# A change to a kernel

A Trainium2 kernel in raw Bass. Each change is traced through the code before it is run; then its result is given, and at the end why.

## The inputs

From the reference program:

~~~python
kernel_name = 'mk_seq_postln_d1_jaxref_r8_3d908b'
~~~

The reference program's inputs, by name, type and shape:

~~~text
L0_attn_x: float32 [4, 1024, 128]
L0_attn_ln_w: float32 [128]
L0_attn_ln_b: float32 [128]
L0_attn_W_in: float32 [128, 512]
L0_attn_conv_w: float32 [256, 1, 4]
L0_attn_conv_b: float32 [256]
L0_attn_W_xproj: float32 [256, 136]
L0_attn_W_dt: float32 [8, 256]
L0_attn_b_dt: float32 [256]
L0_attn_A_log: float32 [256, 64]
L0_attn_D: float32 [256]
L0_attn_W_out: float32 [256, 128]
L0_ffn_router_w: float32 [4, 128, 4]
L0_ffn_router_b: float32 [4, 4]
L0_ffn_ln_g: float32 [4, 4, 128]
L0_ffn_ln_b: float32 [4, 4, 128]
L0_ffn_w1: float32 [4, 4, 128, 512]
L0_ffn_b1: float32 [4, 4, 512]
L0_ffn_w2: float32 [4, 4, 512, 128]
L0_ffn_b2: float32 [4, 4, 128]
~~~

## The kernel

This version passes the check below. Parts that the changes do not touch are left out, as marked.

~~~python
from contextlib import ExitStack
import numpy as np
import concourse.bass as bass
from concourse import mybir
B, L, H = 4, 1024, 128
DI, N, R, KC = 256, 64, 8, 4
NL, E, F = 4, 4, 512
P = 128
HALVES = DI // P
BP = B // 2
TC = 64
NC = L // TC
NCH = BP * NC
DB = 128
NBLK = DI // DB
QD = 16
NQ = DB // QD
GD = 64
QPG = GD // QD
# ... lines 20 to 22 left out
SEG = TC + 1
# ... lines 24 to 31 left out
NIT = BP * (L // TT)
ITEMS = 2 * NIT
PARTS = 3
NT = NCH
EPS = 1e-5
GT = 4
NG = NT // GT
def build(nc, x, vecs, chan, taps, a_log, ident, w_in, w_xproj, w_dt, w_out,
          router_w, router_b, ln_g, ln_b, w1, b1, w2, b2, out):
# ... lines 41 to 55 left out
    with ctx:
        def sb(name, shape, dt=fp32):
            return ctx.enter_context(nc.sbuf_tensor(name, shape, dt))
        def sem(name):
            return ctx.enter_context(nc.semaphore(name))
        PS = ctx.enter_context(nc.psum_tensor("PS", [P, 8, 512], fp32))
# ... lines 62 to 66 left out
        rb_s = sb("rb_s", [P, NL * E])
        g_s = sb("g_s", [P, NL * E])
        lb_s = sb("lb_s", [P, NL * E])
        carry = sb("carry", [P, BP, DI])
# ... lines 71 to 74 left out
        arena = sb("arena", [P, ARENA])
# ... lines 76 to 185 left out
        X = take(NT, H)
# ... lines 187 to 195 left out
        rw_s = take(NL, E, H)
# ... lines 197 to 199 left out
        X1 = take(NT, H)
        b2_s = take(NL, E, H)
# ... lines 202 to 215 left out
        comb = take(2, GT * E)
# ... lines 217 to 221 left out
        st_o = take(GT, 6)
        mv_o = take(GT, 2)
        rs_o = take(GT)
        hT = take(2, GT, 512)
        assert at_[0] <= BST_AT
        at_[0] = BST_AT
        xo = take(2, GT, H)
        assert at_[0] <= C_IN_AT
        at_[0] = C_IN_AT
        b1_s = take(NL * E * GT)
        at_[0] = USZ_AT
        xsum_o = take(GT, H)
# ... lines 234 to 244 left out
        o_var = sem("o_var")
        o_rs = sem("o_rs")
# ... lines 247 to 304 left out
        evacuated = sem("evacuated")
        c_spread = sem("c_spread")
        x1_out = sem("x1_out")
        x_in = sem("x_in")
# ... lines 309 to 325 left out
        f_rt = sem("f_rt")
        f_h = sem("f_h")
        f_gelu = sem("f_gelu")
        f_y = sem("f_y")
        f_yb = sem("f_yb")
        f_half = sem("f_half")
        f_scored = sem("f_scored")
        rw_in = sem("rw_in")
        b1_in = sem("b1_in")
        b2_in = sem("b2_in")
        f_weighted = sem("f_weighted")
# ... lines 337 to 342 stand in the diff
        f_xn = sem("f_xn")
        f_lm = sem("f_lm")
        f_cw = sem("f_cw")
        f_cs = sem("f_cs")
        f_x0 = sem("f_x0")
        f_sum = sem("f_sum")
        f_fin = sem("f_fin")
        f_fl = sem("f_fl")
        f_w = [sem(f"f_w{i}") for i in range(2)]
        f_out = [sem(f"f_out{i}") for i in range(2)]
        FIN0, LG0, XH0 = 1, 1, 1
        NB = NCH * NBLK
        CARRIED = NB - BP * NBLK
# ... lines 356 to 361 left out
        FS0, FY0 = NG * E, 2 * NG * E
        P_LINKS = 2
        HIDDEN = (0, 1, 6)
        Y_BANK = (2, 3, 4, 7)
# ... lines 366 to 369 left out
        def run_layers(eng, begin, step):
            def layer(at_layer, following):
                step(at_layer, 0, 0, None, True, None, None)
                with eng.Fori(0, NG // 2 - 1) as g2:
                    for gp in range(2):
                        make = (following, g2) if following else None
                        step(at_layer, g2 * 2 + gp + 1, 1 - gp, None, True, make if gp == 0 else None,
                             make if gp == 1 else None)
                make = (following, E - 1) if following else None
                step(at_layer, NG - 1, 1, following, following is not None, make, make)
            begin((0, 0, 0))
            layer((0, 0, 0), (1, 0, 1))
            with eng.Fori(1, NL // 2) as l2:
                layer((l2 * 2 - 1, l2 - 1, 1), (l2 * 2, l2, 0))
                layer((l2 * 2, l2, 0), (l2 * 2 + 1, l2, 1))
            layer((NL - 1, NL // 2 - 1, 1), None)
        def apart(eng):
            eng.sem_inc(passed, 1)
        def tokens(v, c, pair):
            return v[pair * 2:pair * 2 + 2, bass.ds(c * TC, TC), :].rearrange("b t h -> t b h")
# ... lines 390 to 399 left out
        def run_blocks(eng, emit):
            for b in range(BP * NBLK):
                emit(0, b // NBLK, b % NBLK, False)
            with eng.Fori(1, NC - 1) as c:
                for b in range(BP * NBLK):
                    emit(c, b // NBLK, b % NBLK, False)
            for b in range(BP * NBLK):
                emit(NC - 1, b // NBLK, b % NBLK, b == BP * NBLK - 1)
        def usz_of(m):
            return usz_last if isinstance(m, int) and m == NCH - 1 else usz
        def xres_of(m):
            return xres_last if isinstance(m, int) and m == NCH - 1 else xres
        def await_post(eng, m):
            if isinstance(m, int) and m == NCH - 1:
                eng.wait_ge(post_last, 80)
            else:
                eng.wait_ge(post_in, 80 * m + 80)
        def turned(m, h):
# ... lines 418 to 423 stand in the diff
            return not isinstance(count, int) or count > 0
        @block.sync
        def _(sp):
            def load_x(k):
                it, bb = k // 2, k % 2
                if k > 1:
                    sp.wait_ge(a_xn, k - 1)
                sp.dma_start(xt[bb], x[it // 2 * 2 + bb, it % 2 * TT:(it % 2 + 1) * TT, :]
                             .rearrange("(s p) h -> p s h", p=P)).then_inc(a_x[bb], 16)
            def store_part(k, w):
# ... lines 434 to 473 left out
            def load_post(c, pair, usz, xres, landed):
# ... lines 475 to 479 left out
                sp.dma_start(xres, tokens(x, c, pair)).then_inc(landed, 16)
# ... lines 481 to 527 left out
            def emit(c, pair, kk, last):
                blk = c * BP * NBLK + pair * NBLK + kk
                chunk = c * BP + pair
# ... lines 531 to 542 left out
                if last:
# ... lines 544 to 546 left out
                    sp.dma_start(rw_s, router_w.rearrange("p (l e h) -> p l e h", l=NL, e=E)).then_inc(rw_in, 16)
# ... lines 548 to 558 left out
            sp.wait_ge(carried, CARRIED)
            sp.wait_ge(x1_out, 16 * (NCH - 2))
            stored = lambda lo, hi: x1_d[lo:hi].rearrange("m p h -> p m h")
            sp.dma_start(X[:, 0:GT], stored(0, GT)).then_inc(x_first, 16)
            sp.dma_start(X[:, GT:NCH - 2], stored(GT, NCH - 2)).then_inc(x_in, 16)
            for m in range(NCH - 2, NCH):
                sp.wait_ge(post_done, m + 1)
                sp.dma_start(x1_d[m], x1c).then_inc(x1_out, 16)
            load_weights(1)
            sp.wait_ge(x1_out, 16 * NCH)
            sp.dma_start(X1, stored(0, NCH)).then_inc(x_in, 16)
# ... lines 570 to 583 stand in the diff
        def _(pool):
            for bb in range(2):
                last = nc.gpsimd.memset(xnT[bb][:, 0:KC - 1], 0.0)
            last.then_inc(a_pad, 1)
            nc.gpsimd.memset(carry[:], 0.0).then_inc(zeroed, 1)
            nc.gpsimd.memset(neg_half[:], -0.5).then_inc(zeroed, 1)
            nc.gpsimd.memset(euler[:], float(np.e)).then_inc(zeroed, 1)
            pool.wait_ge(zeroed, 3)
            def rsqrt(rs, asked, answered, count):
                pool.wait_ge(asked, count)
                nc.gpsimd.tensor_tensor(rs, rs, neg_half[:, 0:rs.shape[-1]], ALU.pow).then_inc(answered, 1)
                pool.wait_ge(answered, count)
                apart(pool)
            def chunk_rsqrt(m):
                pool.wait_ge(p_var, m + 1)
                apart(pool)
                nc.gpsimd.tensor_scalar(rs_m, mv_m[:, :, 1], EPS, None, ALU.add).then_inc(p_eps, 1)
# ... lines 601 to 603 left out
            pool.sem_inc(f_x0, 1)
# ... lines 605 to 608 left out
            pool.sem_inc(f_y, FY0)
            pool.sem_inc(f_gelu, 3)
            pool.sem_inc(f_fin, FIN0)
            pool.sem_inc(f_out[0], 64)
            pool.sem_inc(f_out[1], 64)
            for bb in range(2):
                rsqrt(rs_a[:, bb], a_var, a_rs, bb + 1)
# ... lines 616 to 631 left out
            for k in range(ITEMS):
                bb = k % 2
                if k < ITEMS - 2:
                    rsqrt(rs_a[:, bb], a_var, a_rs, k + 3)
# ... lines 636 to 652 left out
            def slots(group, c, pair, kk, G_):
                blk = c * BP * NBLK + pair * NBLK + kk
# ... lines 655 to 661 left out
            def spread_c(c, pair):
                chunk = c * BP + pair
# ... lines 664 to 674 left out
            def emit(c, pair, kk, last):
                blk = c * BP * NBLK + pair * NBLK + kk
                chunk = c * BP + pair
# ... lines 678 to 702 left out
            def stage_scores(n, g, l):
                pool.wait_ge(f_sum, E * n + E)
                pool.wait_ge(f_lm, n + LG0)
                nc.gpsimd.tensor_tensor(scored, X[:, bass.ds(g * GT, GT), :].unsqueeze(2).broadcast_to([P, GT, E, H]),
                                        rw_s[:, bass.ds(l, 1)].broadcast_to([P, GT, E, H]), ALU.mult
                                        ).then_inc(f_scored, 1)
            def stage_bias(n, l, gp):
                pool.wait_ge(f_cw, n + 1)
                pool.wait_ge(f_yb, n + 1)
                nc.gpsimd.tensor_tensor(weighted, b2_s[:, bass.ds(l, 1)].broadcast_to([P, GT, E, H]),
                                        comb[:, gp].rearrange("p (s e) -> p s e", e=E).unsqueeze(3).broadcast_to(
                                            [P, GT, E, H]), ALU.mult).then_inc(f_weighted, 1)
            def begin(first_layer):
                rsqrt(rs_f, f_var, f_rs, 1)
                chunk_rsqrt(NCH - 2)
                pool.wait_ge(arg_ready, NQ * NB)
                pool.wait_ge(x_first, 16)
                pool.wait_ge(rw_in, 16)
                stage_scores(0, 0, 0)
                chunk_rsqrt(NCH - 1)
                rsqrt(rs_f, f_var, f_rs, 2)
                stage_exp(0)
                pool.wait_ge(y_done, NB)
                pool.wait_ge(b2_in, 16)
                stage_bias(0, 0, 0)
                pool.wait_ge(x_in, 16)
            def step(layer, g, gp, new, more, scale, split):
                n = layer[0] * NG + g
# ... lines 731 to 743 stand in the diff
            nc.scalar.activation(al, al, ACT.Exp).then_inc(a_start, 1)
            def take_xnT(k):
                bb = k % 2
                act.wait_ge(a_tp, k + 1)
                if k > 1:
                    act.wait_ge(a_zp, k - 1)
                    if k // 2 % 2:
                        nc.scalar.activation(xnT[bb][:, 0:KC - 1], xnT[bb][:, TT:], ACT.Identity).then_inc(a_halo, 1)
                        act.wait_ge(a_halo, k // 4 * 2 + bb + 1)
                    else:
                        nc.scalar.activation(xnT[bb][:, 0:KC - 1], ident_s[:, 0:KC - 1], ACT.Identity, scale=0.0)
                nc.scalar.activation(xnT[bb][:, KC - 1:], PS[:, 4 * bb, :], ACT.Identity, bias=vecs_s[:, 1:2],
# ... lines 756 to 762 left out
            def first_part_du(k):
                bb = k % 2
                act.wait_ge(a_dut, k + 1)
                nc.scalar.activation(part[bb][0][:, 1, :], PS[:, 4 * bb + 2:4 * bb + 4, :].rearrange("p k d -> p (k d)"),
# ... lines 767 to 772 left out
            for k in range(ITEMS):
# ... lines 774 to 778 left out
                for h in range(HALVES):
                    last = nc.scalar.activation(u_s[bb][:, h], PS[:, 4 * bb + h, :], ACT.Silu,
# ... lines 781 to 783 left out
                nc.scalar.activation(sz_s[bb], PS[:, 4 * bb + 2:4 * bb + 4, :], ACT.Silu).then_inc(a_sz, 1)
# ... lines 785 to 787 left out
                nc.scalar.activation(dtr_s[bb][N:N + R, :], PS[N:N + R, 4 * bb, :], ACT.Identity).then_inc(a_dtr, 1)
# ... lines 789 to 793 left out
                for h in range(HALVES):
                    last = nc.scalar.activation(mag[bb][:, h], PS[:, 4 * bb + 2 + h, :], ACT.Abs,
# ... lines 796 to 806 left out
            def exponent(s, half):
# ... lines 808 to 810 left out
                nc.scalar.activation(seg(dA[:, half])[:, :, 1:],
                                     PS[:, 0:2, :].rearrange("p j (i t) -> p (j i) t", t=TC), ACT.Exp
                                     ).then_inc(exp_done, 1)
            def take_products(group, G_, r):
# ... lines 815 to 817 left out
                nc.scalar.activation(seg(dB[:, G_])[:, :, 1 + 2 * OCT * r:1 + 2 * OCT * (r + 1)],
                                     PS[:, 2:4, :].rearrange("p o (t d) -> p d (o t)", d=GD), ACT.Identity
                                     ).then_inc(evac_done, 1)
            def evacuate(c, pair, kk):
                blk, chunk = c * BP * NBLK + pair * NBLK + kk, c * BP + pair
                act.wait_ge(y_done, blk + 1)
                if kk == 0 and held(chunk):
                    act.wait_ge(post_t, chunk)
                nc.scalar.activation(ysb[:, kk * DB:(kk + 1) * DB], PS[:, 4 + kk, 0:DB], ACT.Identity
                                     ).then_inc(evacuated, 1)
            def carry_state(c, pair, kk):
                act.wait_ge(scan_done, NQ * (c * BP * NBLK + pair * NBLK + kk + 1))
# ... lines 830 to 834 left out
            def emit(c, pair, kk, last):
                blk, chunk = c * BP * NBLK + pair * NBLK + kk, c * BP + pair
                for q in range(NQ):
# ... lines 838 to 845 left out
                    if q == Q_EVACUATE and held(chunk):
                        evacuate(c if pair else c - 1, 1 - pair, kk)
                    if q == Q_CARRY and held(blk) and not (isinstance(c, int) and c == NC - 1 and pair + kk):
# ... lines 849 to 851 left out
                if last:
                    act.wait_ge(f_w[0], F_LOADS)
                    for e in range(E):
                        nc.scalar.activation(w1g[:, e], w1_s[0][:, e], ACT.Identity, scale=g_s[:, e:e + 1]
                                             ).then_inc(f_g, 1)
            exponent(0, 0)
            act.wait_ge(c_stored[0], 16 * NIT)
            for r in range(QPG):
                take_products(0, 0, r)
            first_part_delta(LAST)
# ... lines 862 to 869 stand in the diff
                l, pair, lp = at_layer
                act.wait_ge(f_w[lp], F_LOADS * (pair + 1))
                act.wait_ge(f_wp, E * l)
                apart(act)
                nc.scalar.activation(expert(w1g, e), expert(w1_s[lp], e), ACT.Identity,
                                     scale=g_s[:, bass.ds(l * E + e, 1)]).then_inc(f_g, 1)
            def stage_norm(n, g, gp):
                if held(n):
                    act.wait_ge(f_xhT, n - 1 + XH0)
                act.wait_ge(f_neg, n + 1)
                for s in range(GT):
                    last = nc.scalar.activation(xhs[:, gp, s], X[:, bass.ds(g * GT + s, 1), :].rearrange("p a h -> p (a h)"),
                                                ACT.Identity, bias=nm_f[:, s:s + 1])
                last.then_inc(f_centred, 1)
                act.wait_ge(f_centred, n + 1)
                act.wait_ge(f_rs, n + 1)
                for s in range(GT):
                    last = nc.scalar.activation(xhs[:, gp, s], xhs[:, gp, s], ACT.Identity, scale=rs_f[:, s:s + 1])
                last.then_inc(f_xn, 1)
            def step(layer, g, gp, new, more, scale, split):
                l, pair, lp = layer
                n = l * NG + g
# ... lines 892 to 900 stand in the diff
                    act.wait_ge(f_y, FY0 + E * n + e - 1)
                    for c in range(GT):
                        act.wait_ge(f_h, E * GT * n + GT * e + c + 1)
# ... lines 904 to 910 stand in the diff
            def turn_x(k):
                bb = k % 2
                pe.wait_ge(a_xn, k + 1)
                if k > 1:
                    pe.wait_ge(a_bc, k - 1)
                    pe.wait_ge(a_dtr, k - 1)
                for s in range(4):
                    last = nc.tensor.transpose(PS[:, 4 * bb, s * P:(s + 1) * P], xn[bb][:, s], ident_s[:])
                last.then_inc(a_tp, 1)
            def inner(k, h):
# ... lines 921 to 925 left out
                for t in range(KC):
                    last = nc.tensor.matmul(PS[:, 4 * bb + h, :], wtap[:, t, h * P:(h + 1) * P],
                                            xnT[bb][:, t:t + TT], start=(t == 0), stop=(t == KC - 1))
                last.then_inc(a_xip, 1)
            def gate_of(k):
# ... lines 931 to 933 left out
                for h in range(HALVES):
                    last = nc.tensor.matmul(PS[:, 4 * bb + 2 + h, :], win_s[:, (2 + h) * P:(3 + h) * P], xnT[bb][:, KC - 1:],
                                            start=True, stop=True)
                last.then_inc(a_zp, 1)
            def turn_du(k):
# ... lines 939 to 942 left out
                for t in range(TT // P):
                    for h in range(HALVES):
                        last = nc.tensor.transpose(
                            PS[:, 4 * bb + 2 + t // 2, t % 2 * DI + h * P:t % 2 * DI + (h + 1) * P],
# ... lines 947 to 955 left out
            for k in range(ITEMS):
                bb = k % 2
                pe.wait_ge(a_u, k + 1)
                for h in range(HALVES):
                    last = nc.tensor.matmul(PS[0:N + R, 4 * bb, :], wx_s[:, h, 0:N + R], u_s[bb][:, h],
# ... lines 961 to 966 left out
                for h in range(HALVES):
                    last = nc.tensor.matmul(PS[:, 4 * bb + 2 + h, :], wdt_s[N:N + R, h * P:(h + 1) * P],
# ... lines 969 to 973 left out
                for t in range(TT // P):
                    for h in range(HALVES):
                        last = nc.tensor.matmul(PS[:, 4 * bb + 1, t * N:(t + 1) * N],
# ... lines 977 to 987 left out
            def arguments(c, pair, kk, q):
                s = (c * BP * NBLK + pair * NBLK + kk) * NQ + q
                if q == 0:
                    pe.wait_ge(dl_in[kk], DL_LOADS * (c * BP + pair + 1))
                if held(s):
                    pe.wait_ge(exp_done, s)
                for j in range(2):
                    last = nc.tensor.matmul(PS[:, j, :], Ast[0:ROWS, kk * (DB // GI) + 2 * q + j, :],
# ... lines 996 to 998 left out
            def products(c, pair, kk, G_, r):
                n = ((c * BP * NBLK + pair * NBLK + kk) * 2 + G_) * QPG + r
                if G_ == 0 and r == 0:
                    pe.wait_ge(du_in[kk], DU_LOADS * (c * BP + pair + 1))
                if held(n):
                    pe.wait_ge(evac_done, n)
                for oct_ in range(2 * r, 2 * r + 2):
                    last = nc.tensor.matmul(PS[:, 2 + oct_ % 2, :], Bst[kk][0:ROWS, oct_, :],
# ... lines 1007 to 1009 left out
            def sum_states(c, pair, kk, part):
                blk, chunk = c * BP * NBLK + pair * NBLK + kk, c * BP + pair
# ... lines 1012 to 1017 left out
                for step in range(part * TC // NQ, (part + 1) * TC // NQ):
                    i, j = step // 4, step % 4
                    last = nc.tensor.matmul(PS[32 * j:32 * j + 32, 4 + kk, 0:DB], cd[:, pair, j, 32 * i:32 * i + 32],
# ... lines 1021 to 1039 left out
            def bias_of_first(e):
# ... lines 1041 to 1043 left out
                for c in range(GT):
                    ec = e * GT + c
                    last = nc.tensor.matmul(PS[:, 3, ec:ec + 1], w1_s[0][:, e, c * P:(c + 1) * P],
# ... lines 1047 to 1051 left out
            def emit(c, pair, kk, last):
                chunk = c * BP + pair
# ... lines 1054 to 1076 left out
            for part in range(NQ):
                sum_states(NC - 1, BP - 1, 1, part)
                if part == 1:
                    project(NCH - 2)
            def stage_xh(n, gp):
                pe.wait_ge(f_xn, n + 1)
                for s in range(GT):
                    last = nc.tensor.transpose(PS[:, xh_bank(n), s * P:(s + 1) * P], xhs[:, gp, s], ident_s[:])
                last.then_inc(f_xhT, 1)
            def bias_of_offset(l, pair, lp, n):
                pe.wait_ge(f_w[lp], F_LOADS * (pair + 1))
                pe.wait_ge(f_sum, FS0 + E * n)
                for ec in range(E * GT):
                    e, c = ec // GT, ec % GT
                    last = nc.tensor.matmul(PS[:, Y_BANK[E - 1], ec:ec + 1], w1_s[lp][:, e, c * P:(c + 1) * P],
                                            lb_s[:, bass.ds(l * E + e, 1)], start=True, stop=True)
                last.then_inc(f_bp, 1)
            def first(n, lp, gp, e):
                for c in range(GT):
                    i = E * GT * n + GT * e + c
                    pe.wait_ge(f_gelu, i + (3 if e == c == 0 else 1))
                    for part_w, part_x in ((0, 0), (0, 1), (1, 0)):
                        last = nc.tensor.matmul(PS[:, HIDDEN[(GT * e + c) % 3], :],
                                                w1p[:, lp, part_w, e, c * P:(c + 1) * P],
                                                xhT[:, gp, part_x],
                                                start=(part_w + part_x == 0), stop=(part_w == 1))
                    last.then_inc(f_h, 1)
            def second(n, lp, e):
                pe.wait_ge(f_gelu, E * GT * n + GT * e + GT + 3)
# ... lines 1106 to 1113 stand in the diff
                stage_xh(0, 0)
                pe.wait_ge(p_link, (NCH - 2) * P_LINKS + 1)
                turn(NCH - 1)
                pe.wait_ge(f_bias, 1)
                pe.wait_ge(f_xhTs, 1)
            def step(layer, g, gp, new, more, scale, split):
                l, pair, lp = layer
                n = l * NG + g
                starts = isinstance(g, int) and g == 0
                if starts:
                    pe.wait_ge(f_wp, l * E + 1)
                pe.wait_ge(f_xhTs, n + 1)
                first(n, lp, gp, 0)
                if starts:
                    pe.wait_ge(f_wp, l * E + E)
                if isinstance(n, int) and n == 0:
# ... lines 1130 to 1142 stand in the diff
                if new:
                    pe.wait_ge(f_bias, new[0] + 1)
                second(n, lp, 3)
            run_layers(pe, begin, step)
        @block.vector
        def _(dve):
            def moments(link, links, src, st, mv, rs, tiles, asked):
                for s in range(tiles):
                    last = nc.vector.bn_stats(st[:, s, :], src(s))
                last.then_inc(link, 1)
                dve.wait_ge(link, links + 1)
                apart(dve)
                for s in range(tiles):
                    last = nc.vector.bn_aggr(mv[:, s, :], st[:, s, :])
                last.then_inc(link, 1)
                dve.wait_ge(link, links + 2)
                nc.vector.tensor_scalar(rs, mv[:, :, 1], EPS, None, ALU.add).then_inc(asked, 1)
            def scaled(src, mv, rs, dst, tiles):
                for s in range(tiles):
                    last = nc.vector.tensor_scalar(dst(s), src(s), mv[:, s, 0:1], rs[:, s:s + 1],
                                                   ALU.subtract, ALU.mult)
                return last
            def input_moments(k):
                bb = k % 2
                dve.wait_ge(a_x[bb], 16 * (k // 2 + 1))
                moments(a_link, 2 * k, lambda s: xt[bb][:, s], st_a[:, bb], mv_a[:, bb], rs_a[:, bb], 4, a_var)
# ... lines 1169 to 1174 left out
            def steps(k):
# ... lines 1176 to 1181 left out
                nc.vector.tensor_tensor(dd[bb][:, 0], lg[bb], rl[bb], ALU.add).then_inc(a_delta, 1)
                dve.wait_ge(a_delta, k + 1)
                nc.vector.tensor_tensor(dd[bb][:, 1], dd[bb][:, 0], u_s[bb], ALU.mult).then_inc(a_du, 1)
            def remainder(k):
# ... lines 1186 to 1189 left out
                nc.vector.tensor_tensor(rest[bb][:, 1], PS[:, 4 * bb + 2:4 * bb + 4, :].rearrange("p k d -> p (k d)"),
# ... lines 1191 to 1197 left out
            for t in range(KC):
                nc.vector.tensor_tensor(wtap[:, t], win_s[:, 0:DI], taps_s[:, t], ALU.mult).then_inc(a_wtap, 1)
            dve.wait_ge(a_start, 1)
            nc.vector.tensor_scalar(al, al, -1.0, None, ALU.mult).then_inc(a_parts, 1)
# ... lines 1202 to 1208 left out
            for h in range(HALVES):
                nc.vector.tensor_scalar(diag_s[:, h], ident_s[:], chan_s[:, h, KC + 2:KC + 3], None, ALU.mult
                                        ).then_inc(diag_done, 1)
            for k in range(ITEMS):
# ... lines 1213 to 1222 left out
                for h in range(HALVES):
                    last = nc.vector.tensor_scalar(rl[bb][:, h], PS[:, 4 * bb + 2 + h, :], chan_s[:, h, KC + 1:KC + 2],
                                                   0.0, ALU.add, ALU.max)
# ... lines 1226 to 1229 left out
                nc.vector.tensor_copy(bc_t[bb][0:N], PS[0:N, 4 * bb, :]).then_inc(a_bc, 1)
                dve.wait_ge(a_mag, 2 * k + 2)
                nc.vector.tensor_scalar(one_p[bb], mag[bb], 1.0, None, ALU.add).then_inc(a_onep, 1)
# ... lines 1233 to 1239 left out
                nc.vector.tensor_copy(b_part[bb][0][:, :, bb, :], by_tile(PS[:, 4 * bb + 1, 0:4 * N])).then_inc(a_bhi, 1)
                dve.wait_ge(a_bhi, k + 1)
                nc.vector.tensor_tensor(b_rest[bb], by_tile(PS[:, 4 * bb + 1, 0:4 * N]), b_part[bb][0][:, :, bb, :],
# ... lines 1243 to 1249 left out
            def gate(m):
                dve.wait_ge(post_t, m + 1)
                for h in range(HALVES):
                    last = nc.vector.tensor_tensor(by_step(G[:, h]), by_step(turned(m, h)),
                                                   by_token(usz_of(m)[:, 1, h]), ALU.mult)
                last.then_inc(g_done, 1)
            def add_residual(m):
                await_post(dve, m)
                dve.wait_ge(out_ready, m + 1)
                nc.vector.scalar_tensor_tensor(xres_of(m), xres_of(m), 2.0, projected(m), ALU.mult, ALU.add
# ... lines 1260 to 1272 left out
            def emit(c, pair, kk, last):
                blk, chunk = c * BP * NBLK + pair * NBLK + kk, c * BP + pair
                for q in range(NQ):
# ... lines 1276 to 1280 left out
                    if q == 0 and held(blk - 1):
                        dve.wait_ge(y_done, blk - 1)
                        dve.wait_ge(carried, min(blk - 1, CARRIED) if isinstance(blk, int) else blk - 1)
# ... lines 1284 to 1286 left out
                    lo = (q % QPG) * QD * SEG
                    nc.vector.tensor_tensor_scan(hb[kk][:, q * QD * SEG:(q + 1) * QD * SEG], dA[:, q % 2],
                                                 dB[:, G_, lo:lo + QD * SEG], 0.0, ALU.mult, ALU.add
# ... lines 1290 to 1326 left out
            nc.vector.memset(order, 0.0).then_inc(f_sum, FS0)
            dve.wait_ge(f_sum, FS0)
            def keep(m):
                dve.wait_ge(y_done, NB - 1)
                dve.wait_ge(post_done, m + 1)
                nc.vector.tensor_copy(X[:, m], x1c).then_inc(f_last, 1)
            F_LINKS = 10
            def at(v, g, s):
                return v[:, bass.ds(g * GT + s, 1), :].rearrange("p a h -> p (a h)")
            def scaled_apart(src, mv, rs, dst, tiles):
                for s in range(tiles):
                    last = nc.vector.scalar_tensor_tensor(dst(s), src(s), mv[:, s, 0:1],
                                                          rs[:, s:s + 1].broadcast_to([P, H]),
                                                          ALU.subtract, ALU.mult)
                return last
            def stage_moments(n, g):
                dve.wait_ge(f_sum, E * n + E)
                if held(n):
                    dve.wait_ge(f_xn, n)
                moments(f_moments, n * 2, lambda s: at(X, g, s), st_f, mv_f, rs_f, GT, f_var)
                nc.vector.tensor_scalar(nm_f, mv_f[:, :, 0], -1.0, None, ALU.mult).then_inc(f_neg, 1)
            def each(v):
                return v.unsqueeze(2).broadcast_to([P, GT, E])
            def stage_scores(n, l):
                dve.wait_ge(f_scored, n + 1)
                dve.wait_ge(f_rt, n + LG0)
                nc.vector.reduce_sum(lgt, scored, AX.X).then_inc(f_lm, 1)
                dve.wait_ge(f_lm, n + 1 + LG0)
                nc.vector.tensor_tensor(lgt, lgt, rb_s[:, bass.ds(l * E, E)].unsqueeze(1).broadcast_to([P, GT, E]),
                                        ALU.add).then_inc(f_link, 1)
                dve.wait_ge(f_link, n * F_LINKS + 1)
                nc.vector.reduce_max(mx, lgt, AX.X).then_inc(f_link, 1)
                dve.wait_ge(f_link, n * F_LINKS + 2)
                nc.vector.tensor_tensor(lgt, lgt, each(mx), ALU.subtract).then_inc(f_lg, 1)
            def stage_router(n, gp):
                dve.wait_ge(f_rt, n + 1 + LG0)
                nc.vector.reduce_sum(sm, ex, AX.X).then_inc(f_link, 1)
# ... lines 1364 to 1366 left out
                nc.vector.tensor_tensor(pr, ex, each(sm), ALU.mult).then_inc(f_link, 1)
# ... lines 1368 to 1378 left out
                nc.vector.reduce_sum(rank, order.rearrange("p s j e -> p s e j"), AX.X).then_inc(f_link, 1)
                dve.wait_ge(f_link, n * F_LINKS + 7)
                nc.vector.scalar_tensor_tensor(selp, rank, 2.0, pr, ALU.is_lt, ALU.mult).then_inc(f_link, 1)
                dve.wait_ge(f_link, n * F_LINKS + 8)
                nc.vector.reduce_sum(sm, selp, AX.X).then_inc(f_link, 1)
# ... lines 1384 to 1386 left out
                cw = comb[:, gp].rearrange("p (s e) -> p s e", e=E)
                nc.vector.tensor_tensor(cw, selp, each(sm), ALU.mult).then_inc(f_cw, 1)
                dve.wait_ge(f_cw, n + 1)
                nc.vector.reduce_sum(csum[:, gp], cw, AX.X).then_inc(f_cs, 1)
            def sum_bias(n):
                dve.wait_ge(f_weighted, n + 1)
                dve.wait_ge(f_x0, n + 1)
                nc.vector.tensor_tensor(weighted[:, :, 0:2], weighted[:, :, 0:2], weighted[:, :, 2:4], ALU.add
                                        ).then_inc(f_half, 1)
                dve.wait_ge(f_half, n + 1)
                nc.vector.tensor_tensor(bias2, weighted[:, :, 0], weighted[:, :, 1], ALU.add).then_inc(f_yb, 1)
            def start_sum(n, g, gp):
                dve.wait_ge(f_yb, n + 2)
                dve.wait_ge(f_cs, n + 1)
                for s in range(GT):
                    last = nc.vector.scalar_tensor_tensor(at(X, g, s), at(X, g, s), csum[:, gp, s:s + 1],
                                                          bias2[:, s], ALU.mult, ALU.add)
                last.then_inc(f_x0, 1)
            def add_expert(n, g, gp, e):
                dve.wait_ge(f_y, FY0 + E * n + e + 1)
                dve.wait_ge(f_x0, n + 2)
                dve.wait_ge(f_sum, FS0 + E * n + e)
                for s in range(GT):
                    last = nc.vector.scalar_tensor_tensor(at(X, g, s), PS[:, Y_BANK[e], s * P:(s + 1) * P],
                                                          comb[:, gp, s * E + e:s * E + e + 1], at(X, g, s),
                                                          ALU.mult, ALU.add)
                last.then_inc(f_sum, 1)
            def split_xh(n, gp):
                dve.wait_ge(f_xhT, n + 1 + XH0)
                nc.vector.tensor_copy(xhT[:, gp, 0], PS[:, xh_bank(n), :]).then_inc(f_xhu, 1)
                dve.wait_ge(f_xhu, n + 1)
                nc.vector.tensor_tensor(xhT[:, gp, 1], PS[:, xh_bank(n), :], xhT[:, gp, 0].bitcast(fp32), ALU.subtract).then_inc(f_xhTs, 1)
            def add_bias(l, lp, first=False):
                dve.wait_ge(b1_in, 16)
                dve.wait_ge(f_bp, l + 1)
# ... lines 1422 to 1438 stand in the diff
                upper_w1(0, 0)
                dve.wait_ge(y_done, NB - 1)
                add_bias(0, 0, True)
                dve.wait_ge(x_first, 16)
                stage_moments(0, 0)
                lower_w1(0, 0)
                add_residual(NCH - 2)
                chunk_stats(NCH - 2)
                chunk_aggregate(NCH - 2)
                split_xh(0, 0)
                gate(NCH - 1)
                chunk_norm(NCH - 2)
                keep(NCH - 2)
                stage_scores(0, 0)
                add_residual(NCH - 1)
                chunk_stats(NCH - 1)
                chunk_aggregate(NCH - 1)
                dve.wait_ge(x_in, 16)
                stage_moments(1, 1)
                stage_router(0, 0)
                chunk_norm(NCH - 1)
                keep(NCH - 1)
                sum_bias(0)
            def step(layer, g, gp, new, more, scale, split):
                l, pair, lp = layer
                n = l * NG + g
                next_l, _, next_lp = new or layer
# ... lines 1466 to 1490 stand in the diff
           L0_attn_W_dt, L0_attn_b_dt, L0_attn_A_log, L0_attn_D, L0_attn_W_out, L0_ffn_router_w, L0_ffn_router_b,
           L0_ffn_ln_g, L0_ffn_ln_b, L0_ffn_w1, L0_ffn_b1, L0_ffn_w2, L0_ffn_b2):
    import concourse.bacc as bacc
    from concourse.bass_utils import run_bass_kernel_spmd
    f = lambda v: np.asarray(v)
    halves = lambda v: f(v).reshape(HALVES, P).T[:, :, None]
    wx = f(L0_attn_W_xproj)
    data = {
        "x": f(L0_attn_x),
        "vecs": np.stack([f(L0_attn_ln_w), f(L0_attn_ln_b)], 1),
# ... lines 1501 to 1506 left out
        "router_w": np.concatenate([f(L0_ffn_router_w).transpose(0, 2, 1).reshape(1, NL * E * H)] * P, 0),
        "router_b": np.concatenate([f(L0_ffn_router_b).reshape(1, NL * E)] * P, 0),
        "ln_g": f(L0_ffn_ln_g).reshape(NL * E, H).T,
        "ln_b": f(L0_ffn_ln_b).reshape(NL * E, H).T,
        "w1": f(L0_ffn_w1),
        "b1": f(L0_ffn_b1).reshape(NL * E * GT, P).T,
        "w2": f(L0_ffn_w2),
        "b2": np.concatenate([f(L0_ffn_b2).reshape(1, NL * E * H)] * P, 0),
# ... lines 1515 to 1525 left out
~~~

## The check

Each version is built for the chip and then run in the instruction-level simulator with its race detector on. The run must end, and the outputs must be finite and agree with the reference within bounds. A version can fail by a data race, a semaphore race, a deadlock, NaN or inf, wrong values, a read of memory that it has not written, or a refusal by the build. The simulator fills memory that was never written with NaN and refuses most reads of bytes that still belong to an earlier tile.

## Change 1, to the kernel above

~~~diff
--- before.py
+++ after.py
@@ -337,6 +337,7 @@
         f_last = sem("f_last")
         f_xhu = sem("f_xhu")
         f_upper = sem("f_upper")
+        y_first = sem("y_first")
         f_neg = sem("f_neg")
         f_centred = sem("f_centred")
         f_wp = sem("f_wp")
@@ -418,6 +419,9 @@
             return PS[:, 7, P + h * P:2 * P + h * P] if isinstance(m, int) and m == NCH - 1 else PS[:, 6, h * P:(h + 1) * P]
         def projected(m):
             return PS[:, 7, 3 * P:] if isinstance(m, int) and m == NCH - 1 else PS[:, 7, 0:P]
+        def y_bank(n, e, s):
+            apart_from_first = isinstance(n, int) and n == NL * NG - 1 and e == E - 1 and s >= GT // 2
+            return 5 if apart_from_first else Y_BANK[e]
         def xh_bank(n):
             return 4 if isinstance(n, int) and n == 0 else 5
         def held(count):
@@ -570,14 +574,21 @@
             for l in range(2, NL):
                 sp.wait_ge(f_y, NG * E * (l + 1))
                 load_weights(l)
-            with sp.Fori(0, NG // 2) as g2:
+            def store_out(g, gp, s):
+                sp.dma_start(tokens(out, g * 2 + s // 2, s % 2), xo[:, gp, s, :]).then_inc(f_out[gp], 16)
+            with sp.Fori(0, NG // 2 - 1) as g2:
                 for gp in range(2):
                     g = g2 * 2 + gp
                     sp.wait_ge(f_fin, g + 1 + FIN0)
                     apart(sp)
                     for s in range(GT):
-                        sp.dma_start(tokens(out, g * 2 + s // 2, s % 2), xo[:, gp, s, :]
-                                     ).then_inc(f_out[gp], 16)
+                        store_out(g, gp, s)
+            sp.wait_ge(f_fin, NG - 1 + FIN0)
+            for s in range(GT):
+                store_out(NG - 2, 0, s)
+            for s in range(GT):
+                sp.wait_ge(f_fin, NG + s // 2 + FIN0)
+                store_out(NG - 1, 1, s)
             sp.wait_ge(f_out[0], 8 * NT + 64)
             sp.wait_ge(f_out[1], 8 * NT + 64)
         @block.gpsimd
@@ -731,13 +742,14 @@
                 if more:
                     rsqrt(rs_f, f_var, f_rs, n + 3)
                     stage_scores(n + 1, 0 if new else g + 1, new[0] if new else layer[0])
+                if isinstance(layer[0], int) and layer[0] == NL - 1 and not (isinstance(g, int) and g == 0):
+                    rsqrt(rs_o, o_var, o_rs, g)
                 if more:
                     stage_exp(n + 1)
                     stage_bias(n + 1, new[0] if new else layer[0], 1 - gp)
-                if isinstance(layer[0], int) and layer[0] == NL - 1 and not (isinstance(g, int) and g == 0):
-                    rsqrt(rs_o, o_var, o_rs, g)
             run_layers(pool, begin, step)
-            rsqrt(rs_o, o_var, o_rs, NG)
+            rsqrt(rs_o[:, 0:GT // 2], o_var, o_rs, NG)
+            rsqrt(rs_o[:, GT // 2:], o_var, o_rs, NG + 1)
         @block.scalar
         def _(act):
             act.wait_ge(weights, WEIGHTS)
@@ -862,8 +874,6 @@
             first_part_du(LAST)
             run_blocks(act, emit)
             evacuate(NC - 1, BP - 1, 0)
-            evacuate(NC - 1, BP - 1, 1)
-            act.dma_start(b2_s, b2.rearrange("p (l e h) -> p l e h", l=NL, e=E)).then_inc(b2_in, 16)
             def expert(v, e):
                 return v[:, bass.ds(e, 1)].rearrange("p a f -> p (a f)")
             def scale_w1(at_layer, e):
@@ -892,9 +902,10 @@
                 if isinstance(g, int) and g == 0:
                     act.wait_ge(f_bias, l + 1)
                 for e in range(E):
-                    if isinstance(n, int) and n == 0 and e == 1:
+                    begins = isinstance(n, int) and n == 0
+                    if begins and e == 2:
                         stage_norm(1, 1, 1)
-                    if more and e == 2:
+                    if more and e == (3 if begins else 2):
                         stage_norm(n + 2, (g + 2) % NG, gp)
                     if scale and e == 1:
                         scale_w1(*scale)
@@ -904,7 +915,11 @@
                         nc.scalar.activation(hT[:, e % 2, c], PS[:, HIDDEN[(GT * e + c) % 3], :], ACT.Gelu,
                                              bias=bias1[:, lp, e * GT + c:e * GT + c + 1]
                                              ).then_inc(f_gelu, 1)
-            run_layers(act, lambda first_layer: stage_norm(0, 0, 0), step)
+            def begin(first_layer):
+                stage_norm(0, 0, 0)
+                evacuate(NC - 1, BP - 1, 1)
+                act.dma_start(b2_s, b2.rearrange("p (l e h) -> p l e h", l=NL, e=E)).then_inc(b2_in, 16)
+            run_layers(act, begin, step)
         @block.tensor
         def _(pe):
             pe.wait_ge(weights, WEIGHTS)
@@ -1106,8 +1121,10 @@
                 pe.wait_ge(f_sum, FS0 + E * n + e - 3)
                 for s in range(GT):
                     for c in range(GT):
-                        last = nc.tensor.matmul(PS[:, Y_BANK[e], s * P:(s + 1) * P], hT[:, e % 2, c, s * P:(s + 1) * P],
+                        last = nc.tensor.matmul(PS[:, y_bank(n, e, s), s * P:(s + 1) * P], hT[:, e % 2, c, s * P:(s + 1) * P],
                                                 w2_s[lp][:, e * GT + c], start=(c == 0), stop=(c == GT - 1))
+                    if isinstance(n, int) and n == NL * NG - 1 and e == E - 1 and s == GT // 2 - 1:
+                        last.then_inc(y_first, 1)
                 last.then_inc(f_y, 1)
             def begin(first_layer):
                 pe.wait_ge(evacuated, NB - 1)
@@ -1130,13 +1147,16 @@
                     project(NCH - 1)
                 if new:
                     bias_of_offset(*new, n)
+                begins = isinstance(n, int) and n == 0
                 first(n, lp, gp, 1)
                 second(n, lp, 0)
-                if more:
+                if more and not begins:
                     stage_xh(n + 1, 1 - gp)
                 first(n, lp, gp, 2)
                 second(n, lp, 1)
                 first(n, lp, gp, 3)
+                if begins:
+                    stage_xh(1, 1)
                 second(n, lp, 2)
                 if isinstance(n, int) and n == 0:
                     pe.wait_ge(p_link, (NCH - 1) * P_LINKS + 1)
@@ -1422,17 +1442,47 @@
                 nc.vector.tensor_tensor(bias1[:, lp], PS[:, 3 if first else Y_BANK[E - 1], 0:E * GT], b1_s[:, bass.ds(l * E * GT, E * GT)],
                                         ALU.add).then_inc(f_bias, 1)
             O_LINKS = 3
-            def finish(g, gp):
+            def finish_moments(g):
                 dve.wait_ge(x_in, 32)
                 dve.wait_ge(f_sum, FS0 + E * (NG * (NL - 1) + g + 1))
                 dve.wait_ge(f_fin, g + FIN0)
                 tiles = lambda v: v[:, bass.ds(g * GT, GT), :]
                 nc.vector.tensor_tensor(xsum_o, tiles(X), tiles(X1), ALU.add).then_inc(f_fl, 1)
                 dve.wait_ge(f_fl, g * O_LINKS + 1)
+                moments(f_fl, g * O_LINKS + 1, lambda s: xsum_o[:, s], st_o, mv_o, rs_o, GT, o_var)
+            def finish_norm(g, gp):
                 dve.wait_ge(f_out[gp], 64 * (g // 2) + 64)
-                moments(f_fl, g * O_LINKS + 1, lambda s: xsum_o[:, s], st_o, mv_o, rs_o, GT, o_var)
                 dve.wait_ge(o_rs, g + 1)
                 scaled_apart(lambda s: xsum_o[:, s], mv_o, rs_o, lambda s: xo[:, gp, s], GT).then_inc(f_fin, 1)
+            def finish_half(half):
+                g, n = NG - 1, NG * NL - 1
+                lo, hi = half * GT // 2, (half + 1) * GT // 2
+                if half == 0:
+                    dve.wait_ge(x_in, 32)
+                    dve.wait_ge(f_fin, g + FIN0)
+                    dve.wait_ge(f_out[1], 64 * (g // 2) + 64)
+                    dve.wait_ge(f_x0, n + 2)
+                    dve.wait_ge(f_sum, FS0 + E * n + E - 1)
+                    dve.wait_ge(y_first, 1)
+                else:
+                    dve.wait_ge(f_y, FY0 + E * n + E)
+                for s in range(lo, hi):
+                    last = nc.vector.scalar_tensor_tensor(at(X, g, s), PS[:, y_bank(n, E - 1, s), s * P:(s + 1) * P],
+                                                          comb[:, 1, s * E + E - 1:s * E + E], at(X, g, s),
+                                                          ALU.mult, ALU.add)
+                last.then_inc(f_last, 1)
+                dve.wait_ge(f_last, 3 + half)
+                links = g * O_LINKS + half * O_LINKS
+                tiles = lambda v: v[:, g * GT + lo:g * GT + hi, :]
+                nc.vector.tensor_tensor(xsum_o[:, lo:hi], tiles(X), tiles(X1), ALU.add).then_inc(f_fl, 1)
+                dve.wait_ge(f_fl, links + 1)
+                moments(f_fl, links + 1, lambda s: xsum_o[:, lo + s], st_o[:, lo:hi], mv_o[:, lo:hi], rs_o[:, lo:hi], GT // 2,
+                        o_var)
+            def finish_half_norm(half):
+                lo = half * GT // 2
+                dve.wait_ge(o_rs, NG + half)
+                scaled_apart(lambda s: xsum_o[:, lo + s], mv_o[:, lo:], rs_o[:, lo:], lambda s: xo[:, 1, lo + s], GT // 2
+                             ).then_inc(f_fin, 1)
             def last_layer(l):
                 return isinstance(l, int) and l == NL - 1
             def begin(first_layer):
@@ -1466,25 +1516,35 @@
                 if more:
                     stage_moments(n + 2, (g + 2) % NG)
                 start_sum(n, g, gp)
+                begins = isinstance(n, int) and n == 0
                 add_expert(n, g, gp, 0)
+                if last_layer(l) and not (isinstance(g, int) and g == 0):
+                    finish_moments(g - 1)
                 if more:
-                    split_xh(n + 1, 1 - gp)
+                    if not begins:
+                        split_xh(n + 1, 1 - gp)
                     stage_scores(n + 1, next_l)
                 if new:
                     add_bias(next_l, next_lp)
                 add_expert(n, g, gp, 1)
+                if last_layer(l) and not (isinstance(g, int) and g == 0):
+                    finish_norm(g - 1, 1 - gp)
                 if more:
                     stage_router(n + 1, 1 - gp)
+                if begins:
+                    split_xh(1, 1)
                 add_expert(n, g, gp, 2)
                 if split:
                     split_w1(*split)
                 if more:
                     sum_bias(n + 1)
-                if last_layer(l) and not (isinstance(g, int) and g == 0):
-                    finish(g - 1, 1 - gp)
-                add_expert(n, g, gp, 3)
+                if not (last_layer(l) and isinstance(g, int) and g == NG - 1):
+                    add_expert(n, g, gp, 3)
             run_layers(dve, begin, step)
-            finish(NG - 1, 1)
+            finish_half(0)
+            finish_half(1)
+            finish_half_norm(0)
+            finish_half_norm(1)
 _INS = ["x", "vecs", "chan", "taps", "a_log", "ident", "w_in", "w_xproj", "w_dt", "w_out",
         "router_w", "router_b", "ln_g", "ln_b", "w1", "b1", "w2", "b2"]
 def kernel(L0_attn_x, L0_attn_ln_w, L0_attn_ln_b, L0_attn_W_in, L0_attn_conv_w, L0_attn_conv_b, L0_attn_W_xproj,
~~~

### Trace

1. Hunks in order.
- Semaphore `y_first` is added.
- `y_bank` is added: PSUM bank 5 for n = 31, e = 3, s ≥ 2, otherwise `Y_BANK[e]`.
- SP stores: the loop is shortened by one trip, and groups 6 and 7 are unrolled (`f_fin`, `f_out`).
- Pool: the `rs_o` rsqrt moves ahead of `stage_exp`, and the last one is split into halves.
- ACT: `evacuate(NC-1, BP-1, 1)` and the `b2_s` load move behind `stage_norm(0,0,0)`. In step 0, norm 1 goes from e=1 to e=2 and norm 2 from e=2 to e=3.
- PE: `second` uses `y_bank` and increments `y_first`. In step 0, `stage_xh(1,1)` moves behind `first(...,3)`.
- DVE: `finish` is split into moments and norm, two half finishes are added, `split_xh(1,1)` moves, and the last `add_expert(...,3)` is dropped.

2. Constants: NC=16, NCH=NT=32, NG=8, NB=64, FS0=32, FY0=64. The last n is 3*8+7=31. There `layer[0]` and g are Python ints, so `y_bank` and the `y_first` test see integers. In the `g2` Fori trips n is an expression, so both tests are False.

3. Can bank 5 collide at n=31? Bank 5 is otherwise `xh_bank(n)`. `stage_xh(31)` is issued in step 30, and step 31 has `more` False. The reader is `split_xh(31)`, and PE waits `f_xhTs, n + 1` = 32 before `first(31,...)`, after both of its reads. While DVE reads bank 7 for s=0,1, PE writes s=2,3 into bank 5 only. The PSUM page of the Trainium skill makes two engines on the same bank and quadrant an error, and names different banks as clean. `last.then_inc(y_first, 1)` sits on the matmul s=1, c=3. Matmuls complete in program order, as the TensorE page states, so both columns are complete. Half 1 waits f_y ≥ 64+128, the completion of s=3.

4. Does the dropped `add_expert(31,...,3)` starve a wait? f_sum stops at 32+127. `finish_half(0)` asks `FS0 + E * n + E - 1` = 32+127. `second(31,3)` asks 32+124, and `finish_moments(6)` asks 32+4*31=32+124. None asks for more among the printed lines.

5. Half arithmetic. `f_last`: two `keep` calls make 2, then 3 and 4, matching `3 + half`. `f_fl`: groups 0 to 6 leave 21. Half 0 adds sum, stats and aggregate (22, 23, 24), with waits 22, then links+1+1=23 and 24. Half 1 starts at 24 and reaches 25, 26, 27 with matching waits. `o_var`: seven, then 8 and 9, and Pool asks 8 and 9. `o_rs` waits are NG+half = 8, 9. Pool raises `rs_o[:, 0:2]` while DVE may write `rs_o[:, 2:4]`; those bytes are disjoint. Shapes are [P,2] for rs, mv[:, :, 1] and `neg_half[:, 0:2]`. Each DVE instruction has at most one PSUM tensor input, `PS[...]`, with `at(X,...)` in SBUF.

6. Reuse of the half buffers: `xsum_o`, `mv_o`, `rs_o` were last read by `finish_norm(6)`. `dve.wait_ge(f_fin, g + FIN0)` = 8 is its count (1+7). `xo[:,1]` was last read by the store of group 5: the wait is f_out[1] ≥ 64*3+64=256, and the seed 64 plus groups 1, 3, 5 give 256, all of them.

7. SP tail: the loop covers groups 0 to 5. Group 6 waits f_fin ≥ 7+1=8. Group 7 waits 9 for s=0,1 and 10 for s=2,3, and the half norms produce 9 and 10. The totals f_out[0] and f_out[1] are 64+4*64=320=8*32+64.

8. Can Pool and DVE lock over `rs_o` in a middle trip, say g=3, n=27? DVE: moments(29), start_sum, add_expert 0, finish_moments(2) raises o_var to 3, scores(28), add_expert 1, finish_norm(2) waits o_rs ≥ 3, router(28). Pool: rsqrt f_var 30, stage_scores(28), rsqrt o_var 3, stage_exp(28), stage_bias(28). Pool's `stage_scores` needs f_lm of n=27, raised a step earlier. The o_var request precedes DVE's scores, and the o_rs answer precedes stage_exp. The router needs exp, which follows on Pool. No cycle. `finish_moments(2)` waits f_fin ≥ 3, and finish_norm(1) gave 3.

9. Step 0 on ACT, PE and DVE. ACT at e=2 runs norm 1: f_neg 2 and f_rs 2 come from DVE `begin` `stage_moments(1, 1)` and Pool `begin`. That DVE line is behind `add_residual(NCH-1)`, which needs `project(NCH-1)`, placed on PE before `first(...,1)`. ACT needs only first 0 and 1 to get there. PE `first(0,2)`, c=3, i=11, waits f_gelu ≥ 12, that is nine gelus with the seed 3, hence ACT past norm 1. This is met.

10. ACT at e=3 runs norm 2: f_xhT ≥ 2. Is that met before `stage_xh(1)`, now late? The XH0 offset of 1 plus `stage_xh(0)` makes 2; the seeding line is left out, but `split_xh`'s wait `n + 1 + XH0` agrees with it. f_neg 3 comes from DVE `stage_moments(2)`, which waits `f_xn` ≥ 2, given by norm 1 at e=2. PE `first(0,3)`, i=15, waits f_gelu 16, so gelu 12, which is behind norm 2. Norm 2 needs nothing from PE beyond `stage_xh(0)`. Then `stage_xh(1,1)` finds f_xn=2.

11. DVE `split_xh(1, 1)` waits f_xhT ≥ 3, after `stage_router(1)`. PE reaches `stage_xh(1,1)` before `second(0,2)`, and what it waits for from DVE until then, f_sum ≥ FS0-2 for `second(0,1)` included, is raised by the end of DVE's `begin`. So the split cannot block its own producer. Step 1 then waits f_xhTs ≥ 2. `stage_xh(2)` overwrites bank 5 after that wait, so DVE's reads are done.

12. The moved evacuation. Old order: evacuate 64, norm 0. New order: norm 0, evacuate 64. Does norm 0 depend on evacuate 64? It waits f_neg 1 and f_rs 1. DVE `stage_moments(0, 0)` stands before `gate(NCH - 1)` and needs `y_done` 63, f_bp and `x_first`. SP's `x_first` needs `x1_out` 16*30, the chunks before 30. Pool's `rsqrt(rs_f, f_var, f_rs, 1)` is first in `begin`. PE `begin` waits `evacuated` 63, the kk=0 evacuation still ahead of norm 0. Then `stage_xh(0,0)` writes bank 4, while evacuate 64 reads `PS[:, 5]`. `turn(NCH-1)` follows, and ACT evacuates without waiting on it. `b2_in` is awaited by Pool after `y_done` 64. No cycle.

13. What is lost with the move: norm 0 used to be behind `y_done` ≥ 64. Now ACT writes `xhs[:, 0]` with only y_done 63 assured, while PE may still run the last `sum_states`. Does `xhs` overlay bytes that this still reads? The layout lines of `xhs`, `cd` and `hb` are left out, so the question stays open. The `b2_s` DMA keeps its position behind the `y_done` 64 wait. `xhT` is written only after `stage_xh(0)`, behind `sum_states` on PE.

14. The first use of bank 5 by `stage_xh(1,1)` needs evacuate 64 to have read it. `turn(NCH-1)` uses `ysb`; its wait is left out. DVE's chain supports the order: f_neg 2 follows `add_residual(NCH-1)`, which follows gate and turn. ACT also issues norm 1 after evacuate 64, and f_xn ≥ 2 is raised by that later ACT instruction, whose queue the PSUM page calls strict FIFO.

15. Weighing: counts, banks and cycles close on the printed lines. The riskiest new access is DVE's bank 7 read during PE's writes, closed by `return 5 if apart_from_first else Y_BANK[e]` with `dve.wait_ge(y_first, 1)`. The remaining risk is a data race on `xhs` through the unseen layout. The forecast is a pass.

Verdict before the run: it passes the check (chance of passing: 75 in 100).

### Result

The version passed the check. It also gave the right result on a Trainium2 chip.

## Why change 1 passed

A near version failed with a data race:

~~~text
RaceCondition: Single-core race (core 0)
WRITE(arena) without proper synchronization with prior op READ(arena) which is PE instruction #6553, but this WRITE is only synchronized with PE instructions through #6548. The current op is SDMA packets on HWDGE queue of Activation (qActDynamicHW) engines 0,1,2,3,4,5,6,7,8,9,10,11,12,13,14,15 (#30 on engine 0).
Prior Instruction I-6499 :  PE Matmult wait:S[evacuated]>=62 out=[dt.float32@PS_set+2560:[[4096, 32], [1, 128]]] in=[dt.float32@arena_set+16513:[[39504, 128], [65, 128]], dt.float32@arena_set+37449:[[39504, 128], [1, 32]]] start_tensor_calc=True stop_tensor_calc=False tile_size=(128, 32) tile_position=(0, 0) 
[cut]
~~~

From that version to this one:

~~~diff
--- before.py
+++ after.py
@@ -420,4 +420,7 @@
         def projected(m):
             return PS[:, 7, 3 * P:] if isinstance(m, int) and m == NCH - 1 else PS[:, 7, 0:P]
+        def y_bank(n, e, s):
+            apart_from_first = isinstance(n, int) and n == NL * NG - 1 and e == E - 1 and s >= GT // 2
+            return 5 if apart_from_first else Y_BANK[e]
         def xh_bank(n):
             return 4 if isinstance(n, int) and n == 0 else 5
@@ -872,5 +875,4 @@
             run_blocks(act, emit)
             evacuate(NC - 1, BP - 1, 0)
-            act.dma_start(b2_s, b2.rearrange("p (l e h) -> p l e h", l=NL, e=E)).then_inc(b2_in, 16)
             def expert(v, e):
                 return v[:, bass.ds(e, 1)].rearrange("p a f -> p (a f)")
@@ -917,4 +919,5 @@
                 stage_norm(0, 0, 0)
                 evacuate(NC - 1, BP - 1, 1)
+                act.dma_start(b2_s, b2.rearrange("p (l e h) -> p l e h", l=NL, e=E)).then_inc(b2_in, 16)
             run_layers(act, begin, step)
         @block.tensor
@@ -1119,5 +1122,5 @@
                 for s in range(GT):
                     for c in range(GT):
-                        last = nc.tensor.matmul(PS[:, Y_BANK[e], s * P:(s + 1) * P], hT[:, e % 2, c, s * P:(s + 1) * P],
+                        last = nc.tensor.matmul(PS[:, y_bank(n, e, s), s * P:(s + 1) * P], hT[:, e % 2, c, s * P:(s + 1) * P],
                                                 w2_s[lp][:, e * GT + c], start=(c == 0), stop=(c == GT - 1))
                     if isinstance(n, int) and n == NL * NG - 1 and e == E - 1 and s == GT // 2 - 1:
@@ -1465,5 +1468,5 @@
                     dve.wait_ge(f_y, FY0 + E * n + E)
                 for s in range(lo, hi):
-                    last = nc.vector.scalar_tensor_tensor(at(X, g, s), PS[:, Y_BANK[E - 1], s * P:(s + 1) * P],
+                    last = nc.vector.scalar_tensor_tensor(at(X, g, s), PS[:, y_bank(n, E - 1, s), s * P:(s + 1) * P],
                                                           comb[:, 1, s * E + E - 1:s * E + E], at(X, g, s),
                                                           ALU.mult, ALU.add)
~~~

The easiest place to break was the `b2_s` load. Once `evacuate(NC - 1, BP - 1, 1)` moved into ACT's `begin`, the load had to follow it, because that evacuation carries the wait `act.wait_ge(y_done, blk + 1)`, here 64. In the passing version `act.dma_start(b2_s, ...)` stands directly after it.

The near version left the load after `evacuate(NC - 1, BP - 1, 0)`, where ACT had waited only for `y_done` 63. The message shows the result: the Activation queue's DMA writes `arena` ordered through PE #6548, while PE #6553 still reads `arena`. The printed matmul waits `S[evacuated]>=62`, has tile size (128, 32) and writes `PS_set+2560`, which is bank 5 at 512 columns a bank: a `sum_states` matmul for `kk` 1. The message does not name `b2_s`; that load is the only ACT DMA that the diff between the two versions moves. The rule, from the code and the message, is that a DMA into reused arena bytes last read by another engine must follow a wait that covers that reader.

The bank hunks guard a second place. PE writes the later slices of the last product while DVE reads the first, so `return 5 if apart_from_first else Y_BANK[e]` keeps them in different banks, as the PSUM page requires. The near version still had one bank there, but its message reports only the `arena` race, so no run shown tells what that bank alone would have done.

The trace in hindsight. Step 13 decided it for the load: `b2_s` "keeps its position behind the `y_done` 64 wait". Step 3 decided it for the banks.

Step 10's count holds: i=15 waits 16, the seed 3 leaves 13 gelus, and the thirteenth, index 12, is the first of e=3 and so behind norm 2. Its last sentence gives the wrong value: PE is then already behind norm 2, so `f_xn` stands at 3, while `stage_xh(1, 1)` asks only for 2, and the conclusion is unharmed. No conclusion of the trace is false.

Step 13 rested on the left-out arena layout; the pass settles that doubt in the simulator, where `xhs` raised no race. Step 10's seed line and step 14's wait in `turn` were left out as well; the run showed neither a hang nor a race there.

To carry over. When an evacuation that carries a completion wait is moved later on a queue, check that each DMA into reused memory which relied on that wait moves behind it too. When a consumer starts on half of a product, check that the half still being written lies in another PSUM bank, or at least in another quadrant.
